# Moving the column half of the frequency-weight transform to another PSUM bank and an earlier slot in the attention pipeline

A Trainium2 kernel in raw Bass, reviewed for correctness before it was run.

## The reference

~~~python
import numpy as np
import jax
import jax.numpy as jnp
def _softmax(x, axis=-1):
    return jax.nn.softmax(x, axis=axis)
def _gelu(x):
    return jax.nn.gelu(x, approximate=True)
def _silu(x):
    return jax.nn.silu(x)
def _sigmoid(x):
    return jax.nn.sigmoid(x)
def _layernorm(x, axis=-1, eps=1e-05):
    m = jnp.mean(x, axis=axis, keepdims=True)
    v = jnp.var(x, axis=axis, keepdims=True)
    return (x - m) / jnp.sqrt(v + eps)
def _scatter_add(tgt, idx, src, axis=0):
    return tgt.at[idx].add(src)
def _segment_sum(src, seg, n):
    return jax.ops.segment_sum(src, seg, n)
kernel_name = 'mk_audio_tower_d1_tok_aud1d1024_r4_da87fd'
def setup_inputs(seed: int=0):
    np.random.seed(seed)
    _w = jnp.asarray
    def _rec_inputs():
        import jax
        import jax.numpy as jnp
        _rk = jax.random.key(seed)
        x = -9.80646e-05 + 1.00041 * jax.random.normal(jax.random.fold_in(_rk, 1), (32, 1024), jnp.float32)
        return x
    x = _rec_inputs()
    def _L0_tok_setup():
        import jax, jax.numpy as jnp
        import numpy as np
        P = 16
        key = jax.random.key(seed)
        ks = jax.random.split(key, 7)
        B, L = (128, 1024)
        I, H = (512, 256)
        F = 2 * P
        s_in = 1.0 / np.sqrt(F)
        s_mid = 1.0 / np.sqrt(I)
        return {'x': jax.random.normal(ks[0], (B, L), jnp.float32), 'W_h': jax.random.normal(ks[1], (I, F), jnp.float32) * s_in, 'b_h': jax.random.normal(ks[2], (I,), jnp.float32) * s_in, 'W_o': jax.random.normal(ks[3], (H, I), jnp.float32) * s_mid, 'b_o': jax.random.normal(ks[4], (H,), jnp.float32) * s_mid, 'W_r': jax.random.normal(ks[5], (H, F), jnp.float32) * s_in, 'b_r': jax.random.normal(ks[6], (H,), jnp.float32) * s_in}
    _L0_tok_all = _L0_tok_setup()
    _L0_tok_in = {k: v for k, v in _L0_tok_all.items() if k in ('W_h', 'b_h', 'W_o', 'b_o', 'W_r', 'b_r')}
    del _L0_tok_all
    def _L0_attn_setup():
        import jax, jax.numpy as jnp
        import numpy as np
        import math
        B, S, E, H = (2, 512, 256, 16)
        D = E // H
        key = jax.random.key(seed)
        ks = jax.random.split(key, 5)
        scale_p = 1.0 / math.sqrt(D)
        return {'x': jax.random.normal(ks[0], (B, S, E), dtype=jnp.float32), 'Wq': jax.random.normal(ks[1], (D, D), dtype=jnp.float32) * scale_p, 'Wk': jax.random.normal(ks[2], (D, D), dtype=jnp.float32) * scale_p, 'Wv': jax.random.normal(ks[3], (D, D), dtype=jnp.float32) * scale_p, 'W_out': jax.random.normal(ks[4], (E, E), dtype=jnp.float32) * (1.0 / math.sqrt(E)), 'b_out': jnp.zeros((E,), dtype=jnp.float32)}
    _L0_attn_all = _L0_attn_setup()
    _L0_attn_in = {k: v for k, v in _L0_attn_all.items() if k in ('Wq', 'Wk', 'Wv', 'W_out', 'b_out')}
    del _L0_attn_all
    def _L0_ffn_setup():
        import jax, jax.numpy as jnp
        import numpy as np
        B, N, D = (4, 512, 256)
        SPARSITY = 0.01
        key = jax.random.key(seed)
        k1, k2, k3 = jax.random.split(key, 3)
        x = jax.random.normal(k1, (B, N, D), dtype=jnp.float32)
        spatial = jax.random.normal(k2, (D, D), dtype=jnp.float32) * 0.02
        freq = jnp.fft.fft(spatial, axis=-1)
        k = int(D * SPARSITY)
        mag = jnp.abs(freq)
        kth = jax.lax.top_k(mag, k)[0][:, -1:]
        w_sparse = jnp.where(mag >= kth, freq, 0.0 + 0j)
        bias = jax.random.normal(k3, (D,), dtype=jnp.float32) * 0.01
        return {'x': x, 'w_freq_real': jnp.real(w_sparse).astype(jnp.float32), 'w_freq_imag': jnp.imag(w_sparse).astype(jnp.float32), 'bias': bias}
    _L0_ffn_all = _L0_ffn_setup()
    _L0_ffn_in = {k: v for k, v in _L0_ffn_all.items() if k in ('w_freq_real', 'w_freq_imag', 'bias')}
    del _L0_ffn_all
    return {'x': x, 'L0_tok_W_h': _L0_tok_in['W_h'], 'L0_tok_b_h': _L0_tok_in['b_h'], 'L0_tok_W_o': _L0_tok_in['W_o'], 'L0_tok_b_o': _L0_tok_in['b_o'], 'L0_tok_W_r': _L0_tok_in['W_r'], 'L0_tok_b_r': _L0_tok_in['b_r'], 'L0_attn_Wq': _L0_attn_in['Wq'], 'L0_attn_Wk': _L0_attn_in['Wk'], 'L0_attn_Wv': _L0_attn_in['Wv'], 'L0_attn_W_out': _L0_attn_in['W_out'], 'L0_attn_b_out': _L0_attn_in['b_out'], 'L0_ffn_w_freq_real': _L0_ffn_in['w_freq_real'], 'L0_ffn_w_freq_imag': _L0_ffn_in['w_freq_imag'], 'L0_ffn_bias': _L0_ffn_in['bias']}
def reference(x, L0_tok_W_h, L0_tok_b_h, L0_tok_W_o, L0_tok_b_o, L0_tok_W_r, L0_tok_b_r, L0_attn_Wq, L0_attn_Wk, L0_attn_Wv, L0_attn_W_out, L0_attn_b_out, L0_ffn_w_freq_real, L0_ffn_w_freq_imag, L0_ffn_bias):
    import jax
    import jax.numpy as jnp
    def _L0_tok_ref(x, W_h, b_h, W_o, b_o, W_r, b_r):
        import jax, jax.numpy as jnp
        import numpy as np
        P = 16
        B, L = x.shape
        pad = -L % P
        mask = jnp.ones_like(x)
        if pad > 0:
            x = jnp.pad(x, ((0, 0), (pad, 0)))
            mask = jnp.pad(mask, ((0, 0), (pad, 0)))
        xp = x.reshape(B, -1, P)
        mp = mask.reshape(B, -1, P)
        x_cat = jnp.concatenate([xp, mp], axis=-1)
        hid = jax.nn.silu(jnp.einsum('bnf,if->bni', x_cat, W_h) + b_h)
        out = jnp.einsum('bni,hi->bnh', hid, W_o) + b_o
        res = jnp.einsum('bnf,hf->bnh', x_cat, W_r) + b_r
        return out + res
    def _L0_attn_ref(x, Wq, Wk, Wv, W_out, b_out):
        import jax, jax.numpy as jnp
        import numpy as np
        import math
        B, S, E, H = (2, 512, 256, 16)
        D = E // H
        b, s, e = x.shape
        xh = x.reshape(b, s, H, D)
        q = jnp.einsum('bshd,ed->bshe', xh, Wq)
        k = jnp.einsum('bshd,ed->bshe', xh, Wk)
        v = jnp.einsum('bshd,ed->bshe', xh, Wv)
        energy = jnp.einsum('bqhd,bkhd->bhqk', q, k) / jnp.sqrt(jnp.float32(e))
        attn = jax.nn.softmax(energy, axis=-1)
        out = jnp.einsum('bhqk,bkhd->bqhd', attn, v).reshape(b, s, e)
        return out @ W_out.T + b_out
    def _L0_ffn_ref(x, w_freq_real, w_freq_imag, bias):
        import jax, jax.numpy as jnp
        import numpy as np
        B, N, D = (4, 512, 256)
        SPARSITY = 0.01
        w = jax.lax.complex(w_freq_real, w_freq_imag)
        x_freq = jnp.fft.fft(x, axis=-1)
        y_freq = jnp.einsum('bnd,do->bno', x_freq, w)
        y = jnp.real(jnp.fft.ifft(y_freq, axis=-1))
        return y + bias
    h = _L0_tok_ref(x, L0_tok_W_h, L0_tok_b_h, L0_tok_W_o, L0_tok_b_o, L0_tok_W_r, L0_tok_b_r)
    h = h + _L0_attn_ref(_layernorm(h, axis=-1), L0_attn_Wq, L0_attn_Wk, L0_attn_Wv, L0_attn_W_out, L0_attn_b_out)
    h = h + _L0_ffn_ref(_layernorm(h, axis=-1), L0_ffn_w_freq_real, L0_ffn_w_freq_imag, L0_ffn_bias)
    return h
_drawn_inputs = setup_inputs
def setup_inputs(seed=0):
    import zlib
    import numpy as np
    out = dict(_drawn_inputs(seed))
    spreads = {'L0_attn_b_out': (0.0, 0.1)}
    factors = {'L0_ffn_bias': 8.0}
    for name, (base, spread) in spreads.items():
        noise = np.random.default_rng([zlib.crc32(name.encode()), seed]).standard_normal(out[name].shape)
        drawn = base * np.exp(spread * noise) if base else spread * noise
        out[name] = jnp.asarray(drawn.astype(out[name].dtype))
    for name, factor in factors.items():
        out[name] = (out[name] * factor).astype(out[name].dtype)
    return out
~~~

## The kernel before

This version passed the check below.

Parts that the change does not touch are left out, as marked.

~~~python
from contextlib import ExitStack
import concourse.bass as bass
import numpy as np
from concourse import mybir
F32 = mybir.dt.float32
BF16 = mybir.dt.bfloat16
F32R = mybir.dt.float32r
ALU = mybir.AluOpType
ACT = mybir.ActivationFunctionType
AX_X = mybir.AxisListType.X
P = 128
BATCH, LENGTH = 32, 1024
PATCH = 16
TOK = LENGTH // PATCH
TERMS = 6
TERM = PATCH + 1
STACK = TERMS * TERM
HID = 512
NC = HID // P
D = 256
HEADS, HD = 16, 16
T = BATCH * TOK // P
GROUP = 4
HALF = D // P
QUADS = 4
EPS = 1e-5
def launch_constants():
    k = np.arange(P)[:, None].astype(np.float64)
    n = np.arange(D)[None, :].astype(np.float64)
    cosine = np.cos(2 * np.pi * k * n / D)
    sine = np.sin(2 * np.pi * k * n / D)
    sine[0] = np.cos(np.pi * n[0])
    r = np.arange(P)
    head_blocks = (r[:, None] // HD == r[None, :] // HD).astype(np.float32)
    parity = (np.stack([r // HD % 2, r // HD % 2, r // TOK, r // TOK], 1) == [0, 1, 0, 1]).astype(np.float32)
    return {
        "identity": np.eye(P, dtype=np.float32),
        "head_blocks": head_blocks,
        "parity": parity,
        "cosine": cosine.astype(np.float32),
        "sine": sine.astype(np.float32),
    }
FOLDED = np.concatenate([np.arange(P), [P], np.arange(D - 1, P, -1)])
def audio_tower_kernel(nc, a, out):
    with ExitStack() as ctx:
        def sb(name, shape, dtype=F32):
            return ctx.enter_context(nc.sbuf_tensor(name, shape, dtype))
        def sem(name):
            return ctx.enter_context(nc.semaphore(name))
# ... lines 50 to 52 left out
        parity = sb("parity_sb", [P, 4])
        cosine = sb("cosine_sb", [P, D])
        sine = sb("sine_sb", [P, D])
        bh = sb("bh", [P, NC])
        br = sb("br", [P, HALF])
# ... lines 58 to 78 left out
        cols = sb("cols", [P, 4, P])
        halfway = sb("halfway", [P, 2, D])
        mix_w = sb("mix_w", [P, HALF, D])
        bout_bc = sb("bout_bc", [P, D])
        fbias_bc = sb("fbias_bc", [P, D])
# ... lines 84 to 121 left out
        bank = [ctx.enter_context(nc.psum_tensor(f"bank{i}", [P, 512], F32)) for i in range(8)]
        bank16 = [b[:].bitcast(BF16) for b in bank]
        HID_BANK, MIX_BANK = (0, 1), (5, 6)
        HALFWAY_BANK = (3, 6)
        T1_BANK, SIDE_BANK, PROJ_BANK, PV_BANK = 4, 5, 6, 7
        b_loaded = sem("b_loaded")
        x_loaded, w_loaded, wo_loaded = sem("x_loaded"), sem("w_loaded"), sem("wo_loaded")
# ... lines 129 to 139 left out
        rows_set, cols_set = sem("rows_set"), sem("cols_set")
        halfway_done, halfway_copied, mixw_done, mixw_copied = (
            sem("halfway_done"), sem("halfway_copied"), sem("mixw_done"), sem("mixw_copied"))
        hi_done, lo_done, wo_split = sem("hi_done"), sem("lo_done"), sem("wo_split")
        hid_done, silu_done, mix_done = sem("hid_done"), sem("silu_done"), sem("mix_done")
# ... lines 145 to 151 left out
        half_sums_done, sums_done, inv_done, inv_spread = (
            sem("half_sums_done"), sem("sums_done"), sem("inv_done"), sem("inv_spread"))
        side_turned, side_copied = sem("side_turned"), sem("side_copied")
        p_turned, p_copied, pv_done, on_set = sem("p_turned"), sem("p_copied"), sem("pv_done"), sem("on_set")
        proj_done, h2_done = sem("proj_done"), sem("h2_done")
# ... lines 157 to 163 left out
        def first(t, n):
            return isinstance(t, int) and t < n
        def at(i, n):
            return isinstance(i, int) and i == n
        def has(t):
            return not isinstance(t, int) or 0 <= t < T
        X_SLOTS = (slice(0, 3), slice(3, 5), slice(5, 6))
        W_SLOTS = (slice(1, 6, 2), slice(2, 5, 2), slice(0, 1))
# ... lines 172 to 175 left out
        def _(sp):
# ... lines 177 to 188 left out
            for name, dst in (("wr", fr), ("wi", fi)):
                sp.dma_start(dst[:], a[name].rearrange("(c p) n -> p c n", p=P)).then_inc(freq_loaded, 16)
            sp.dma_start(cosine[:], a["cosine"]).then_inc(freq_loaded, 16)
            sp.dma_start(sine[:], a["sine"]).then_inc(freq_loaded, 16)
            sp.dma_start(fbias_bc[:], a["bias"].partition_broadcast(P)).then_inc(bias_loaded, 16)
            def store(t, par):
                sp.wait_ge(y_set, t + 1)
                sp.dma_start(tile_of(out_tok, t), y[par][:]).then_inc(y_stored[par], 16)
            with sp.Fori(0, T // 2) as u:
                store(2 * u, 0)
                store(2 * u + 1, 1)
            for par in range(2):
                sp.wait_ge(y_stored[par], 16 * (T // 2))
        @block.scalar
        def _(act):
            act.dma_start(wf_raw[:, 0:NC, :], a["W_h"].rearrange("(p c) f -> p c f", p=P)).then_inc(w_loaded, 16)
            act.dma_start(wf_raw[:, NC:, :], a["W_r"].rearrange("(p c) f -> p c f", p=P)).then_inc(w_loaded, 16)
            act.wait_ge(const_set, 1)
            nc.scalar.activation(warm[:], half_neg[:, 0:1], ACT.Silu)
            act.wait_ge(x_loaded, 16)
            for part, src in enumerate((xs, *x_rest)):
                n = X_SLOTS[part].stop - X_SLOTS[part].start
                if part > 0:
                    act.wait_ge(x_rest_set, part)
                nc.scalar.activation(x_slots[:, :, X_SLOTS[part], 0:PATCH],
                                     src[:].unsqueeze(2).to_broadcast([P, T, n, PATCH]), ACT.Copy).then_inc(x_placed, 1)
            for g in range(2):
                act.wait_ge(x_turned, g + 1)
                nc.scalar.activation(x_termsT[:, g * HID:(g + 1) * HID], bank16[6 + g][:, 0:HID],
                                     ACT.Copy).then_inc(x_copied, 1)
            def wo_leading(chunks):
                for c in chunks:
                    act.wait_ge(wo_turned, c + 1)
                    nc.scalar.activation(wo_hi[:, c, :], bank[2 + c][:, 0:D], ACT.Copy).then_inc(wo_copied, 1)
            def silu(t, par):
                act.wait_ge(hid_done, t + 1)
                if not first(t, 2):
                    act.wait_ge(mix_done, t - 1)
                nc.scalar.activation(hid_hi[:, par, :], bank[HID_BANK[par]][:], ACT.Silu).then_inc(hi_done, 1)
                nc.scalar.activation(hidT[:, par, :], bank[HID_BANK[par]][:], ACT.Silu).then_inc(silu_done, 1)
            def copy_h(t, par):
                act.wait_ge(mix_done, t + 1)
                nc.scalar.activation(tile_of(h_all, t), bank[MIX_BANK[par]][:, 0:D], ACT.Copy).then_inc(h_copied, 1)
            wo_leading((0, 1))
            silu(0, 0)
            wo_leading((2, 3))
            silu(1, 1)
            copy_h(0, 0)
            silu(2, 0)
            copy_h(1, 1)
            with act.Fori(1, T // 2 - 1) as u:
                silu(2 * u + 1, 1)
                copy_h(2 * u, 0)
                silu(2 * u + 2, 0)
                copy_h(2 * u + 1, 1)
            def normalize(t, par):
                act.wait_ge(shift1_done, (t // (T // 2) + 1) if isinstance(t, int) else 2)
                if not first(t, 2):
                    act.wait_ge(xblk_same, t - 1)
                    act.wait_ge(xblk_crossed, t - 1)
                nc.scalar.activation(xh[par][:], tile_of(h_all, t), ACT.Identity,
                                     bias=shift1[:, bass.ds(t, 1)], scale=rstd1[:, bass.ds(t, 1)]).then_inc(xh_set, 1)
            def spread_inverse(t):
                act.wait_ge(inv_done, t + 1)
                for half in range(HALF):
                    last = nc.scalar.activation(
                        inv_rows[:, half, :, :].rearrange("p (q e) d -> p q e d", e=2),
                        inv_sum[:, :, half, :].unsqueeze(3).to_broadcast([P, QUADS, 2, HD]), ACT.Copy)
                last.then_inc(inv_spread, 1)
            def exponent(t, j):
                act.wait_ge(shifted, QUADS * t + j + 1)
                nc.scalar.activation(probs[:, j, :], probs[:, j, :], ACT.Exp).then_inc(exp_done, 1)
            def copy_side(lo, hi, n):
                act.wait_ge(side_turned, n)
                nc.scalar.activation(sideT[:, lo:hi], bank[SIDE_BANK][:, lo:hi], ACT.Copy).then_inc(side_copied, 1)
            def copy_xT(t):
                act.wait_ge(x1_turned, t + 1)
                nc.scalar.activation(xT[:], bank[T1_BANK][:, 0:D], ACT.Copy).then_inc(xT_copied, 1)
            def copy_xzT(t):
                act.wait_ge(x1_turned, t + 1)
                for e in range(2):
                    nc.scalar.activation(xzT[:, :, e, :], bank[T1_BANK][:, 0:D].rearrange("p (g k) -> p g k", k=TOK),
                                         ACT.Copy, scale=parity[:, e:e + 1]).then_inc(xzT_copied, 1)
            def copy_q(t):
                act.wait_ge(q_done, t + 1)
                nc.scalar.activation(qT[:].rearrange("p a t -> p (a t)"), bank[PV_BANK][:, 0:D],
                                     ACT.Copy).then_inc(q_copied, 1)
            def copy_p(t, part):
                act.wait_ge(p_turned, 2 * t + part + 1)
                nc.scalar.activation(pT[:, 4 * part:4 * part + 4, :].rearrange("p a t -> p (a t)"),
                                     bank[(SIDE_BANK, T1_BANK)[part]][:], ACT.Copy).then_inc(p_copied, 1)
            def copy_halfway(c):
                act.wait_ge(halfway_done, c + 1)
                nc.scalar.activation(halfway[:, c, :], bank[HALFWAY_BANK[c]][:, 0:D], ACT.Copy).then_inc(halfway_copied, 1)
            def copy_value_weights():
                for c in range(HALF):
                    act.wait_ge(value_done, c + 1)
                    nc.scalar.activation(value_w[:, c, :], bank[2 + c][:, 0:D], ACT.Copy).then_inc(value_copied, 1)
            def copy_mix_weights():
                act.wait_ge(mixw_done, HALF)
                nc.scalar.activation(mix_w[:].rearrange("p c n -> p (c n)"), bank[SIDE_BANK][:],
                                     ACT.Copy, scale=1.0 / D).then_inc(mixw_copied, 1)
            def step(i, par):
                if has(i):
                    spread_inverse(i)
                if has(i + 2):
                    normalize(i + 2, par)
                if has(i) or has(i - 1):
                    copy_side(0 if has(i - 1) else D, 2 * D if has(i) else D, i + 1)
                if has(i + 1):
                    exponent(i + 1, 0)
                if at(i, -1):
                    copy_xT(i + 2)
                if has(i + 1):
                    exponent(i + 1, 1)
                if has(i + 2):
                    if not at(i, -1):
                        copy_xT(i + 2)
                        copy_xzT(i + 2)
                if has(i + 1):
                    exponent(i + 1, 2)
                    exponent(i + 1, 3)
                if at(i, -1):
                    copy_xzT(i + 2)
                    copy_halfway(1)
                if at(i, 0):
                    copy_mix_weights()
                if has(i + 2):
                    copy_q(i + 2)
                if has(i + 1):
                    copy_p(i + 1, 0)
                    copy_p(i + 1, 1)
                if at(i, -1):
                    copy_value_weights()
            act.wait_ge(att_loaded, 80)
            normalize(0, 0)
            silu(T - 1, 1)
            copy_halfway(0)
            copy_xT(0)
            copy_xzT(0)
            copy_h(T - 2, 0)
            copy_q(0)
            nc.scalar.activation(warm[:], half_neg[:, 0:1], ACT.Exp)
            copy_h(T - 1, 1)
            for i in range(-1, 2):
                step(i, i % 2)
            with act.Fori(1, T // 2 - 1) as u:
                step(2 * u, 0)
                step(2 * u + 1, 1)
            for i in range(T - 2, T + 1):
                step(i, i % 2)
        @block.gpsimd
        def _(pool):
            nc.gpsimd.memset(half_neg[:], -0.5).then_inc(const_set, 1)
            nc.gpsimd.memset(w_terms[:, :, STACK:P], 0.0).then_inc(const_set, 1)
            nc.gpsimd.memset(x_terms[:, :, STACK:P], 0.0).then_inc(const_set, 1)
            nc.gpsimd.memset(x_slots[:, :, 0:3, PATCH], 1.0).then_inc(const_set, 1)
            nc.gpsimd.memset(x_slots[:, :, 3:TERMS, PATCH], 0.0).then_inc(const_set, 1)
            for i in range(2):
                nc.gpsimd.memset(xblk[i][:], 0.0).then_inc(const_set, 1)
            pool.wait_ge(ident_loaded, 16)
            nc.gpsimd.tensor_copy(ident16[:], ident[:]).then_inc(ident16_set, 1)
            pool.wait_ge(att_loaded, 80)
            nc.gpsimd.tensor_copy(wrep[:].rearrange("p i (r d) -> p i r d", d=HD),
                                  wqk[:].unsqueeze(2).to_broadcast([HD, 3, P // HD, HD])).then_inc(reps_set, 1)
            nc.gpsimd.tensor_copy(erep[:].rearrange("p (r d) -> p r d", d=HD),
                                  ident[0:HD, 0:HD].unsqueeze(1).to_broadcast([HD, P // HD, HD])).then_inc(reps_set, 1)
            pool.wait_ge(const_set, 7)
            pool.wait_ge(freq_loaded, 64)
            nc.gpsimd.tensor_tensor(rows[:, 0, :], fr[:, 0, :], fr[:, 1, :], ALU.add).then_inc(rows_set, 1)
            nc.gpsimd.tensor_tensor(rows[:, 1, :], fi[:, 0, :], fi[:, 1, :], ALU.subtract).then_inc(rows_set, 1)
            nc.gpsimd.tensor_tensor(rows[:, 2, :], fi[:, 0, :], fi[:, 1, :], ALU.add).then_inc(rows_set, 1)
            nc.gpsimd.tensor_tensor(rows[:, 3, :], fr[:, 1, :], fr[:, 0, :], ALU.subtract).then_inc(rows_set, 1)
            pool.wait_ge(rows_set, 4)
            nc.gpsimd.tensor_copy(rows[0:1, 0, :], fr[0:1, 0, :]).then_inc(rows_set, 1)
            nc.gpsimd.tensor_copy(rows[0:1, 1, :], fr[0:1, 1, :]).then_inc(rows_set, 1)
            nc.gpsimd.tensor_copy(rows[0:1, 2, :], fi[0:1, 0, :]).then_inc(rows_set, 1)
            nc.gpsimd.tensor_copy(rows[0:1, 3, :], fi[0:1, 1, :]).then_inc(rows_set, 1)
            pool.wait_ge(rows_set, 8)
            for i in range(2):
                nc.gpsimd.tensor_tensor(cols[:, i, 1:P], rows[:, i, 1:P], rows[:, i, P + 1:D], ALU.add)
                nc.gpsimd.tensor_copy(cols[:, i, 0:1], rows[:, i, 0:1]).then_inc(cols_set, 1)
            for i in range(2):
                nc.gpsimd.tensor_tensor(cols[:, 2 + i, 1:P], rows[:, 2 + i, P + 1:D], rows[:, 2 + i, 1:P],
                                        ALU.subtract)
                nc.gpsimd.tensor_copy(cols[:, 2 + i, 0:1], rows[:, i, P:P + 1]).then_inc(cols_set, 1)
            pool.wait_ge(bias_loaded, 32)
            def residual_bias(g):
                tiles = slice(GROUP * g, GROUP * (g + 1))
                pool.wait_ge(h_copied, GROUP * (g + 1))
                nc.gpsimd.tensor_tensor(hb_all[:, tiles, :], h_all[:, tiles, :],
                                        bout_bc[:].unsqueeze(1).to_broadcast([P, GROUP, D]),
                                        ALU.add).then_inc(hb_done, 1)
            def inv_std1(half):
                tiles = slice(T // 2 * half, T // 2 * (half + 1))
                pool.wait_ge(ve1_done, half + 1)
                nc.gpsimd.tensor_tensor(rstd1[:, tiles], ve1[:, tiles], half_neg[:, tiles],
                                        ALU.pow).then_inc(rstd1_done, 1)
            residual_bias(0)
            residual_bias(1)
            inv_std1(0)
            residual_bias(2)
            def halve_sums(t, part):
                quads = slice(2 * part, 2 * part + 2)
                pr = probs[:, quads, :].rearrange("p q (h s k) -> p (q h) s k", s=2, k=TOK // 2)
                nc.gpsimd.tensor_tensor(half_sums[:, quads, :, :].rearrange("p q h k -> p (q h) k"),
                                        pr[:, :, 0, :], pr[:, :, 1, :], ALU.add).then_inc(half_sums_done, 1)
            def place_same(par):
                for b in range(2):
                    last = nc.gpsimd.tensor_scalar(
                        xblk[par][:, b, :].rearrange("p (g e d) -> p g e d", e=2, d=HD)[:, :, b, :],
                        xh[par][:].rearrange("p (g e d) -> p g e d", e=2, d=HD)[:, :, b, :],
                        parity[:, 2 + b:3 + b], 1.0, ALU.mult, ALU.mult)
                last.then_inc(xblk_same, 1)
            def inv_std2(t):
                pool.wait_ge(ve2_done, t + 1)
                if not first(t, 1):
                    pool.wait_ge(xh2_set, t)
                nc.gpsimd.tensor_tensor(rstd2[:], ve2[:], half_neg[:, 0:1], ALU.pow).then_inc(rstd2_done, 1)
            def add_bias(t, par):
                if not first(t, 2):
                    pool.wait_ge(y_set, t - 1)
                nc.gpsimd.tensor_tensor(h2b[par][:], h2[:], fbias_bc[:], ALU.add).then_inc(h2b_done, 1)
            def step(i, par):
                if has(i + 1):
                    pool.wait_ge(exp_done, QUADS * (i + 1) + 2)
                    if not first(i + 1, 1):
# ... lines 416 to 441 left out
        def _(dve):
            def place_w(part, src):
                n = len(range(*W_SLOTS[part].indices(TERMS)))
                nc.vector.tensor_copy(w_slots[:, :, W_SLOTS[part], :],
                                      src[:].unsqueeze(2).to_broadcast([P, NC + HALF, n, TERM])).then_inc(w_placed, 1)
            def w_remainder(part, src):
                dve.wait_ge(w_placed, part + 1)
                nc.vector.tensor_tensor(wb_rest[part][:], src[:], w_slots[:, :, W_SLOTS[part].start, :],
                                        ALU.subtract).then_inc(w_rest_set, 1)
            def x_remainder(part, src):
                dve.wait_ge(x_placed, part + 1)
                nc.vector.tensor_tensor(x_rest[part][:], src[:], x_slots[:, :, X_SLOTS[part].start, 0:PATCH],
                                        ALU.subtract).then_inc(x_rest_set, 1)
            dve.wait_ge(w_loaded, 32)
# ... lines 456 to 554 left out
            def divide(t):
                dve.wait_ge(side_copied, t + 1)
                dve.wait_ge(pv_done, t + 1)
                nc.vector.tensor_tensor(onT[:].rearrange("p a t -> p (a t)"), bank[PV_BANK][:, 0:D],
                                        sideT[:, D:2 * D], ALU.mult).then_inc(on_set, 1)
            def finish(t, par):
# ... lines 561 to 563 left out
                dve.wait_ge(freq_done, t + 1)
                nc.vector.tensor_tensor(y[par][:], bank[SIDE_BANK][:, 0:D], h2b[par][:], ALU.add).then_inc(y_set, 1)
            def residual(t):
                if not first(t, 1):
                    dve.wait_ge(h2b_done, t)
                dve.wait_ge(proj_done, t + 1)
                nc.vector.tensor_tensor(h2[:], bank[PROJ_BANK][:, 0:D], tile_of(hb_all, t), ALU.add).then_inc(h2_done, 1)
                dve.wait_ge(h2_done, t + 1)
                nc.vector.bn_stats(stats2[:], h2[:]).then_inc(stats2_done, 1)
# ... lines 573 to 588 left out
            def step(i, par):
                if has(i - 1) and not at(i, T - 1):
                    finish(i - 1, 1 - par)
                if has(i):
                    residual(i)
                if has(i + 2) and not at(i, -2):
                    place_crossed(i + 2, par)
                if has(i):
                    variance(i)
                if at(i, T - 1):
                    finish(i - 1, 1 - par)
                if has(i + 1):
# ... lines 601 to 613 left out
                if has(i + 2):
                    shift(i + 2, 2)
                    shift(i + 2, 3)
                if at(i, -2):
                    place_crossed(i + 2, par)
            dve.wait_ge(const_set, 7)
# ... lines 620 to 634 left out
        def _(pe):
# ... lines 636 to 656 left out
                last = pe.transpose(bank16[1][:, c * P:(c + 1) * P], w_terms[:, NC + c, :], ident16[:])
            last.then_inc(w_turned, 1)
            def hidden(t, par):
                if not first(t, 2):
                    pe.wait_ge(silu_done, t - 1)
                for c in range(NC):
                    last = pe.matmul(bank[HID_BANK[par]][:, c * P:(c + 1) * P], w_termsT[:, c * P:(c + 1) * P],
                                     x_termsT[:, bass.ds(t * P, P)], start=True, stop=True)
                last.then_inc(hid_done, 1)
            def mix(t, par):
                pe.wait_ge(hi_done, t + 1)
                if not first(t, 2):
                    pe.wait_ge(h_copied, t - 1)
                for c in range(NC):
                    for w in (wo_hi, wo_lo):
                        pe.matmul(bank[MIX_BANK[par]][:, 0:D], hid_hi[:, par, c * P:(c + 1) * P], w[:, c, :],
                                  start=(c == 0 and w is wo_hi), stop=False)
                pe.wait_ge(lo_done, t + 1)
                for c in range(NC):
                    pe.matmul(bank[MIX_BANK[par]][:, 0:D], hid_lo[:, par, c * P:(c + 1) * P], wo_hi[:, c, :],
                              start=False, stop=False)
                pe.matmul(bank[MIX_BANK[par]][:, 0:D], x_termsT[:, bass.ds(t * P, P)], wr_termsT[:],
                          start=False, stop=True).then_inc(mix_done, 1)
            pe.wait_ge(wo_loaded, 16)
            turn_wo((0, 1))
            pe.wait_ge(w_copied, 1)
            pe.wait_ge(x_copied, 1)
            hidden(0, 0)
            turn_wo((2, 3))
            pe.wait_ge(w_copied, 2)
            hidden(1, 1)
            pe.wait_ge(x_copied, 2)
            turn_stacks(8, 8, 7)
            pe.wait_ge(wo_split, NC)
            mix(0, 0)
            hidden(2, 0)
            pe.wait_ge(reps_set, 2)
            pe.matmul(bank[4][:, 0:P], wrep[:, 0, :], wrep[:, 1, :], start=True, stop=True).then_inc(small_done, 1)
            pe.matmul(bank[4][:, P:2 * P], erep[:], wrep[:, 2, :], start=True, stop=True).then_inc(small_done, 1)
            pe.wait_ge(wout_loaded, 16)
            for c in range(HALF):
                for k in range(HALF):
                    last = pe.transpose(bank[2 + c][:, k * P:(k + 1) * P], wout_raw[:, k, c * P:(c + 1) * P], ident[:])
                last.then_inc(wout_turned, 1)
            mix(1, 1)
            pe.wait_ge(wout_copied, HALF)
            pe.wait_ge(x_late_copied, 1)
            with pe.Fori(1, T // 2 - 1) as u:
                hidden(2 * u + 1, 1)
                mix(2 * u, 0)
                hidden(2 * u + 2, 0)
                mix(2 * u + 1, 1)
            def scores(t):
                for j in range(QUADS):
                    if not first(t, 1):
                        pe.wait_ge(shifted, QUADS * (t - 1) + j + 1)
                    if at(t, 1) and j in (2, 3):
                        pe.wait_ge(value_copied, j - 1)
                    rows32 = slice(32 * j, 32 * j + 32)
                    for half in range(HALF):
                        for b in range(2):
                            last = pe.matmul(bank[j][TOK * b:TOK * b + TOK, half * P:(half + 1) * P],
                                             qT[rows32, half, TOK * b:TOK * b + TOK],
                                             xzT[rows32, 2 * half + b, :, :].rearrange("p e k -> p (e k)"),
                                             start=True, stop=True)
                    last.then_inc(scores_done, 1)
            def side(i):
                if has(i):
                    pe.wait_ge(p_copied, 2 * i + 1)
                if has(i - 1):
                    pe.wait_ge(xh2_set, i)
                    for half in range(HALF):
                        last = pe.transpose(bank[SIDE_BANK][:, half * P:(half + 1) * P],
                                            xh2[:, half * P:(half + 1) * P], ident[:])
                if has(i):
                    pe.wait_ge(inv_spread, i + 1)
                    for half in range(HALF):
                        last = pe.transpose(bank[SIDE_BANK][:, D + half * P:D + (half + 1) * P],
                                            inv_rows[:, half, :, :].rearrange("p h d -> p (h d)"),
                                            ident[:])
                last.then_inc(side_turned, 1)
            def weigh(t, par):
                pe.wait_ge(xblk_same, t + 1)
                pe.wait_ge(xblk_crossed, t + 1)
                pe.wait_ge(p_copied, 2 * (t + 1))
                for half in range(HALF):
                    for b in range(2):
                        for j in range(QUADS):
                            last = pe.matmul(bank[PV_BANK][32 * j:32 * j + 32, half * P + TOK * b:half * P + TOK * (b + 1)],
                                             xblk[par][:, b, half * P + 32 * j:half * P + 32 * j + 32],
                                             pT[:, 2 * j + half, TOK * b:TOK * b + TOK], start=True, stop=True)
                last.then_inc(pv_done, 1)
            def mix_freq(t):
                pe.wait_ge(side_copied, t + 2)
                for half in range(HALF):
                    last = pe.matmul(bank[SIDE_BANK][:, 0:D], sideT[:, half * P:(half + 1) * P], mix_w[:, half, :],
                                     start=(half == 0), stop=(half == HALF - 1))
                last.then_inc(freq_done, 1)
            def project(t):
                pe.wait_ge(on_set, t + 1)
                if not first(t, 1):
                    pe.wait_ge(h2_done, t)
                for half in range(HALF):
                    last = pe.matmul(bank[PROJ_BANK][:, 0:D], onT[:, half, :], value_w[:, half, :],
                                     start=(half == 0), stop=(half == HALF - 1))
                last.then_inc(proj_done, 1)
            def turn_x(t, par):
                pe.wait_ge(xh_set, t + 1)
                if not first(t, 2):
                    pe.wait_ge(p_copied, 2 * (t - 1))
                for half in range(HALF):
                    last = pe.transpose(bank[T1_BANK][:, half * P:(half + 1) * P], xh[par][:, half * P:(half + 1) * P],
                                        ident[:])
                last.then_inc(x1_turned, 1)
            def turn_p(t, part):
                pe.wait_ge(exp_done, QUADS * t + 2 * part + 2)
                if part == 0 and at(t, 1):
                    pe.wait_ge(mixw_copied, 1)
                if part == 0 and not first(t, 2):
                    pe.wait_ge(y_set, t - 1)
                if part == 1 and has(t + 1):
                    pe.wait_ge(xzT_copied, 2 * (t + 2))
                for k in range(4):
                    j, half = 2 * part + k // 2, k % 2
                    last = pe.transpose(bank[(SIDE_BANK, T1_BANK)[part]][:, k * P:(k + 1) * P],
                                        probs[:, j, half * P:(half + 1) * P], ident[:])
                last.then_inc(p_turned, 1)
            def query(t):
                pe.wait_ge(xT_copied, t + 1)
                if not first(t, 2):
                    pe.wait_ge(on_set, t - 1)
                for half in range(HALF):
                    last = pe.matmul(bank[PV_BANK][:, half * P:(half + 1) * P], score_w[:],
                                     xT[:, half * P:(half + 1) * P], start=True, stop=True)
                last.then_inc(q_done, 1)
            def value_weights():
                pe.wait_ge(shifted, QUADS)
                for c in range(HALF):
                    pe.matmul(bank[2 + c][:, 0:D], wv_blocks[:], woutT[:, c, :], start=True, stop=True).then_inc(value_done, 1)
            def rows_spectrum(c):
                pe.wait_ge(cols_set, 4)
                pe.matmul(bank[HALFWAY_BANK[c]][:, 0:D], cols[:, 2 * c, :], cosine[:], start=True, stop=False)
                pe.matmul(bank[HALFWAY_BANK[c]][:, 0:D], cols[:, 2 * c + 1, :], sine[:], start=False,
                          stop=True).then_inc(halfway_done, 1)
            def cols_spectrum():
                pe.wait_ge(halfway_copied, 2)
                pe.wait_ge(side_copied, 1)
                for c in range(HALF):
                    pe.matmul(bank[SIDE_BANK][:, c * D:(c + 1) * D], halfway[:, 0, c * P:(c + 1) * P], cosine[:],
                              start=True, stop=False)
                    pe.matmul(bank[SIDE_BANK][:, c * D:(c + 1) * D], halfway[:, 1, c * P:(c + 1) * P], sine[:],
                              start=False, stop=True).then_inc(mixw_done, 1)
            def step(i, par):
                if has(i + 1):
                    pe.wait_ge(xzT_copied, 2 * (i + 2))
                    pe.wait_ge(q_copied, i + 2)
                    scores(i + 1)
                if has(i) or has(i - 1):
                    side(i)
                if has(i):
                    weigh(i, par)
                if has(i + 2):
                    turn_x(i + 2, par)
                if at(i, -1):
                    pe.wait_ge(h_copied, T)
                    rows_spectrum(1)
                if at(i, 0):
                    cols_spectrum()
                if at(i, T - 1):
                    project(i)
                if has(i - 1):
                    mix_freq(i - 1)
                if has(i) and not at(i, T - 1):
                    project(i)
                if has(i + 2):
                    query(i + 2)
                if has(i + 1):
                    turn_p(i + 1, 0)
                    if at(i, -1):
                        value_weights()
                    turn_p(i + 1, 1)
            hidden(T - 1, 1)
            rows_spectrum(0)
            turn_x(0, 0)
            mix(T - 2, 0)
            query(0)
            mix(T - 1, 1)
            pe.wait_ge(silu_done, T)
            pe.wait_ge(halfway_copied, 1)
            for i in range(-1, 2):
                step(i, i % 2)
            with pe.Fori(1, T // 2 - 1) as u:
                step(2 * u, 0)
                step(2 * u + 1, 1)
            for i in range(T - 2, T + 1):
                step(i, i % 2)
_INS = {
    "x": "x", "L0_tok_W_h": "W_h", "L0_tok_b_h": "b_h", "L0_tok_W_o": "W_o", "L0_tok_b_o": "b_o",
    "L0_tok_W_r": "W_r", "L0_tok_b_r": "b_r", "L0_attn_Wq": "Wq", "L0_attn_Wk": "Wk", "L0_attn_Wv": "Wv",
    "L0_attn_W_out": "W_out", "L0_attn_b_out": "b_out", "L0_ffn_w_freq_real": "wr", "L0_ffn_w_freq_imag": "wi",
    "L0_ffn_bias": "bias",
}
def kernel(**inputs):
    import concourse.bacc as _bacc
    from concourse.bass_utils import run_bass_kernel_spmd as _run
    nc = _bacc.Bacc("TRN2", target_bir_lowering=False, num_devices=1)
    arrays, args = {}, {}
    data = {short: np.asarray(inputs[name]) for name, short in _INS.items()}
    for short in ("wr", "wi"):
        data[short] = data[short][FOLDED][:, FOLDED]
    data.update(launch_constants())
    for short, v in data.items():
        v = np.ascontiguousarray(v)
        arrays[f"in_{short}"] = v
        args[short] = nc.dram_tensor(f"in_{short}", v.shape, mybir.dt.from_np(v.dtype), kind="ExternalInput").ap()
    out = nc.dram_tensor("out_0", (BATCH, TOK, D), F32, kind="ExternalOutput").ap()
    audio_tower_kernel(nc, args, out)
    r = _run(nc, [arrays], core_ids=[0])
    return r.results[0]["out_0"]
~~~

## The change

The one-off column transform that produces `mix_w` is taken off `SIDE_BANK`, where it delayed the probability transposes of tile 1. It now runs in `PROJ_BANK`, which is idle until the first projection. Its matmuls are issued right after `scores(1)`, and ScalarE copies the result between the first two exponents of tile 1. The `mixw_copied` wait moves from `turn_p` to `project(0)`, the next writer of that bank.

~~~diff
--- before.py
+++ after.py
@@ -285,9 +285,9 @@
                     act.wait_ge(value_done, c + 1)
                     nc.scalar.activation(value_w[:, c, :], bank[2 + c][:, 0:D], ACT.Copy).then_inc(value_copied, 1)
             def copy_mix_weights():
                 act.wait_ge(mixw_done, HALF)
-                nc.scalar.activation(mix_w[:].rearrange("p c n -> p (c n)"), bank[SIDE_BANK][:],
+                nc.scalar.activation(mix_w[:].rearrange("p c n -> p (c n)"), bank[PROJ_BANK][:],
                                      ACT.Copy, scale=1.0 / D).then_inc(mixw_copied, 1)
             def step(i, par):
                 if has(i):
                     spread_inverse(i)
@@ -298,8 +298,10 @@
                 if has(i + 1):
                     exponent(i + 1, 0)
                 if at(i, -1):
                     copy_xT(i + 2)
+                if at(i, 0):
+                    copy_mix_weights()
                 if has(i + 1):
                     exponent(i + 1, 1)
                 if has(i + 2):
                     if not at(i, -1):
@@ -310,10 +312,8 @@
                     exponent(i + 1, 3)
                 if at(i, -1):
                     copy_xzT(i + 2)
                     copy_halfway(1)
-                if at(i, 0):
-                    copy_mix_weights()
                 if has(i + 2):
                     copy_q(i + 2)
                 if has(i + 1):
                     copy_p(i + 1, 0)
@@ -753,8 +753,10 @@
                                      start=(half == 0), stop=(half == HALF - 1))
                 last.then_inc(freq_done, 1)
             def project(t):
                 pe.wait_ge(on_set, t + 1)
+                if at(t, 0):
+                    pe.wait_ge(mixw_copied, 1)
                 if not first(t, 1):
                     pe.wait_ge(h2_done, t)
                 for half in range(HALF):
                     last = pe.matmul(bank[PROJ_BANK][:, 0:D], onT[:, half, :], value_w[:, half, :],
@@ -769,10 +771,8 @@
                                         ident[:])
                 last.then_inc(x1_turned, 1)
             def turn_p(t, part):
                 pe.wait_ge(exp_done, QUADS * t + 2 * part + 2)
-                if part == 0 and at(t, 1):
-                    pe.wait_ge(mixw_copied, 1)
                 if part == 0 and not first(t, 2):
                     pe.wait_ge(y_set, t - 1)
                 if part == 1 and has(t + 1):
                     pe.wait_ge(xzT_copied, 2 * (t + 2))
@@ -799,19 +799,20 @@
                 pe.matmul(bank[HALFWAY_BANK[c]][:, 0:D], cols[:, 2 * c + 1, :], sine[:], start=False,
                           stop=True).then_inc(halfway_done, 1)
             def cols_spectrum():
                 pe.wait_ge(halfway_copied, 2)
-                pe.wait_ge(side_copied, 1)
                 for c in range(HALF):
-                    pe.matmul(bank[SIDE_BANK][:, c * D:(c + 1) * D], halfway[:, 0, c * P:(c + 1) * P], cosine[:],
+                    pe.matmul(bank[PROJ_BANK][:, c * D:(c + 1) * D], halfway[:, 0, c * P:(c + 1) * P], cosine[:],
                               start=True, stop=False)
-                    pe.matmul(bank[SIDE_BANK][:, c * D:(c + 1) * D], halfway[:, 1, c * P:(c + 1) * P], sine[:],
+                    pe.matmul(bank[PROJ_BANK][:, c * D:(c + 1) * D], halfway[:, 1, c * P:(c + 1) * P], sine[:],
                               start=False, stop=True).then_inc(mixw_done, 1)
             def step(i, par):
                 if has(i + 1):
                     pe.wait_ge(xzT_copied, 2 * (i + 2))
                     pe.wait_ge(q_copied, i + 2)
                     scores(i + 1)
+                if at(i, 0):
+                    cols_spectrum()
                 if has(i) or has(i - 1):
                     side(i)
                 if has(i):
                     weigh(i, par)
~~~

## The check

The check is the build for the chip, then a run in the instruction-level simulator with its race detector on. The run must end, and the outputs must be finite and agree with the reference within bounds. The ways it can end:

A. it passes
B. a data race: two accesses to the same memory (SBUF, PSUM or DRAM) that nothing orders, a PSUM bank conflict among them
C. a semaphore race: a wait that different increments can meet, or an increment or clear that is not ordered with a wait and can change what the wait sees
D. deadlock or hang: instructions wait on each other for ever, whether the build finds the cycle, the simulator stops, or the run times out
E. NaN or inf turns up in an output or on the way
F. wrong values: finite, but they differ from the reference by more than the check allows
G. a read of memory that was never written or still holds another tile's data, or an access out of bounds
H. the build refuses the kernel: no space, an operand or instruction that the hardware rules do not allow, or a check of the builder such as low-precision accumulation
I. the chip stops the program with an error

## The review, before the run

**Issue order on PE in step 0.** The change adds `if at(i, 0): cols_spectrum()` after `scores(i + 1)`. The earlier listing already has `if at(i, 0): cols_spectrum()` after `turn_x` and `rows_spectrum(1)`. No hunk removes it: the last one ends at `weigh(i, par)`, and its 19 to 20 line count is used up by the edits shown. With i = 0, PE therefore issues `scores(1)`, `cols_spectrum()`, `side(0)`, `weigh(0)`, `turn_x(2)`, `cols_spectrum()` again, `project(0)`. This place deserves the least trust.

**PROJ_BANK (bank 6) in step 0.**
- The first call writes all 512 columns and raises `mixw_done` to 2.
- ScalarE passes `act.wait_ge(mixw_done, HALF)` and reads the whole bank in `copy_mix_weights`.
- The second call writes the same 512 columns, starting with `start=True`. Its only wait is `pe.wait_ge(halfway_copied, 2)`, met since step -1.

For safety, something between the two calls must imply that the ScalarE read is over. The PE waits in between are:
- `side(0)`: `p_copied >= 1` and `inv_spread >= 1`. The first comes from step -1; the second comes from `spread_inverse(0)`, which precedes the copy.
- `weigh(0)`: `xblk_same >= 1`, `xblk_crossed >= 1`, `p_copied >= 2`, all available before the copy.
- `turn_x(2)`: `xh_set >= 3` from `normalize(2)`, which ScalarE runs before `copy_side`, `exponent(1, 0)` and the copy; and `p_copied >= 2`.

None of them follows `copy_mix_weights`. The new `pe.wait_ge(mixw_copied, 1)` sits in `project(0)`, after the second call. The write and the read of bank 6 are unordered.

They are also close in time. ScalarE cannot reach the copy before `side_turned >= 1` and `exponent(1, 0)`. Meanwhile PE has only the 16 small matmuls of `weigh(0)` and two transposes before it rewrites the bank. The PSUM page of the Trainium skill says that a TensorE write and a ScalarE read in one bank and quadrant collide. Equal final values do not help, because between `start=True` and the sine matmul the bank holds only the cosine part.

**Semaphore counts.** `mixw_done` ends at 4 instead of 2. Its only wait is for 2, and both of those increments come from the first call in PE order. `mixw_copied` is raised once and awaited once, at 1.

**First call.** Bank 6 last held `rows_spectrum(1)`, which ScalarE drains in `copy_halfway(1)`; `halfway_copied >= 2` covers that. `mix(T - 1, 1)` was covered earlier by `pe.wait_ge(h_copied, T)`. Safe.

**SIDE_BANK without the old waits.** `turn_p(1, 0)` overwrites it after `side(0)`. Before that, `project(0)` waits for `on_set >= 1`, and `divide(0)` waits for `side_copied >= 1`. `exp_done >= 6` also follows `copy_side` in ScalarE order. Dropping `side_copied >= 1` from `cols_spectrum` is right because it no longer touches bank 5. Safe.

**`mix_w`.** `mix_freq(0)` runs in step 1, after `project(0)` has waited for `mixw_copied`. Safe.

**Deadlock.** The copy needs `mixw_done >= 2`, issued before `side(0)`. `exponent(1, 0)` needs a shift of `scores(1)`, issued earlier still. `project(0)` waits for the copy, and no visible wait makes the copy depend on `project(0)`. No cycle is found.

**Loops, shapes, numerics.** `at` is false for a symbolic index, so the `Fori` bodies are unchanged. Two 256-column fp32 blocks fill exactly one bank. The scale `1.0 / D` is untouched. No new unwritten read appears.

A 3%, B 90%, C 2%, D 1%, E 0.5%, F 2.5%, G 0.5%, H 0.3%, I 0.2%.

Forecast: B

## The result

The version failed with a data race.

~~~text
PsumBankConflict: PSUM bank conflict (core 0): PE WRITE(bank6) and the earlier Activation READ(bank6) both use PSUM bank 6, partitions 0-31, and nothing orders them: the earlier instruction is Activation instruction #87 and engine PE is only synchronized with Activation instructions through #84. Two engines may not access one 2048-byte PSUM bank within the same 32-partition quadrant at the same time, reads included and whether or not their bytes overlap (here partitions 0-127 on Activation and 0-127 on PE): the bank is one single-ported RAM per partition and the hardware does not arbitrate. On trn2 the NEFF runs to completion and NRT reports TRAINIUM_NC_ERROR_TYPE_PSUM_COLLISION (NRT_EXEC_COMPLETED_WITH_ERR, code 1004), a colliding read can return corrupted data and a colliding Activation or DVE write is mostly dropped; measured for every pairing of a PE write, an Activation read or write and a DVE read or write in one block, clean across quadrants and across banks. Order the two with a semaphore wait, or put them on different banks. (neuron-cc's scheduler fences such pairs, in a pass concourse does not run; Tile serializes the accesses to each PSUM bank.)
Prior Instruction I-234 : ACT Activation wait:S[mixw_done]>=2 out=[dt.float32@mix_w_set:[[512, 128], [1, 512]]] in=[dt.float32@bank6_set:[[512, 128], [1, 512]], 0, 0.00390625, 0] func=ActivationFunctionType.Copy  update:S[mixw_copied]++1
Current Instruction I-1411 :  PE Matmult wait:S[halfway_copied]>=2 out=[dt.float32@bank6_set:[[512, 128], [1, 256]]] in=[dt.float32@cosine_sb_set:[[256, 128], [1, 256]], dt.float32@halfway_set:[[512, 128], [1, 128]]] start_tensor_calc=True stop_tensor_calc=False tile_size=(128, 128) tile_position=(0, 0) 
~~~

## The repair

A later version passed the same check. Against the failing version:

~~~diff
--- before.py
+++ after.py
@@ -815,20 +815,18 @@
                 if has(i) or has(i - 1):
                     side(i)
                 if has(i):
                     weigh(i, par)
                 if has(i + 2):
                     turn_x(i + 2, par)
                 if at(i, -1):
                     pe.wait_ge(h_copied, T)
                     rows_spectrum(1)
-                if at(i, 0):
-                    cols_spectrum()
                 if at(i, T - 1):
                     project(i)
                 if has(i - 1):
                     mix_freq(i - 1)
                 if has(i) and not at(i, T - 1):
                     project(i)
                 if has(i + 2):
                     query(i + 2)
                 if has(i + 1):
~~~

## Why

**The fault.** After the change, PE's `step` runs the column transform twice when `i` is 0. The last hunk adds a call straight after `scores(i + 1)`:

`if at(i, 0): cols_spectrum()`

The old call, with the same two lines, is still in place after `turn_x` and the `rows_spectrum(1)` block. No hunk removes it. The change also points `cols_spectrum` at `bank[PROJ_BANK]`, which is bank 6, so both calls write that bank.

**Order of events in step 0.**
1. PE issues `scores(1)`. The first `cols_spectrum()` then writes bank 6 and raises `mixw_done` to 2.
2. PE goes on through `side(0)`, `weigh(0)` and `turn_x(2)`.
3. ScalarE runs the two activations of `spread_inverse(0)`, then `normalize(2)`, `copy_side`, `exponent(1, 0)` and `copy_mix_weights()`. The last of these reads all of bank 6.
4. PE reaches the old `cols_spectrum()` call. Its only wait is `pe.wait_ge(halfway_copied, 2)`, already met since step -1. Its first matmul writes bank 6 again, and nothing orders it after the read in 3.

The new `pe.wait_ge(mixw_copied, 1)` stands in `project`, which PE reaches only after that second write.

**The tool's numbers.** The prior instruction carries `S[mixw_done]>=2` and `S[mixw_copied]++1`, so it is `copy_mix_weights`, numbered 87. Counting back one number per activation, `exponent(1, 0)` is 86, `copy_side` is 85 and `normalize(2)` is 84. The message says PE is synchronized through 84. That fits `turn_x(2)`, which waits for `xh_set` to reach 3, the increment of `normalize(2)`. No later PE wait before the second call reaches further.

The current instruction multiplies by `cosine_sb`, has `start_tensor_calc=True`, and waits on `S[halfway_copied]>=2`. That is the opening matmul of `cols_spectrum`. It is the second call, because the first one precedes the read through `mixw_done`.

**The repair.** It deletes two lines:

`if at(i, 0):`
`cols_spectrum()`

Both are the old call after `rows_spectrum(1)`; the other lines of the hunk are context. With them gone, the next PE write to bank 6 after the ScalarE read is `project(0)`. That one waits for `mixw_copied`, raised by the copy itself, so the write is held until the read has completed. `mixw_done` also stops at `HALF` instead of running on to twice that.

This is a cure. The unordered write no longer exists, and the wait the change had already placed now guards the real next writer. The rest of the change is untouched by the repair and passed with it: the move to `PROJ_BANK`, the earlier ScalarE copy, and the dropped waits in `turn_p` and `cols_spectrum`.

**Not settled.** The run stopped at this conflict, so it does not show whether `mix_w` would have come out wrong. Keeping both calls and waiting for `mixw_copied` before the second should also order the two, at the cost of repeated work (not run). The runs shown give no timing, so they do not say whether the move pays.

## On a chip

Yes, if the two overlap in time. The Trainium skill's PSUM page says the hardware neither arbitrates nor stalls when a TensorE write meets a ScalarE read in one bank and quadrant: the run ends with status 1004 and the read mostly gets wrong data, and the tool message agrees on the arbitration and the status and says a colliding read can return corrupted data. By the code, a read that fell between the cosine and sine matmuls of the second call would also find only part of the sum; no chip run is shown.

## The review in hindsight

The review was right in both letter and cause. The deciding step was to lay the hunks over the earlier listing and notice that the old call survives: "No hunk removes it", supported by the hunk's line count.

It then listed every PE wait between the two calls and checked that none of them reaches the ScalarE copy. It found that `xh_set >= 3` goes no further than `normalize(2)`. The tool's "through #84" agrees with that, three activations before the copy at 87.

It also did not let the matching final values excuse the second write. It named the cosine-only state between `start=True` and the sine matmul.

Its lines marked safe, such as `SIDE_BANK` without the old waits and the first call into bank 6, are borne out by the passing repair, which leaves all of them as they were.

## What to carry to other kernels

When a change moves a call, look for a removal at the old place as well as an addition at the new one; a diff that only adds leaves both running. When a PSUM bank's guard is moved to "the next writer", list every write to that bank in program order and check that none stands between the writes that the guarded read consumes and the guard. A repeated write of equal values still conflicts with another engine's access that nothing orders against it: PSUM accesses have to be ordered by bank and quadrant, whatever the data.
